# A change to a kernel

A Trainium2 kernel in raw Bass. Each change is traced through the code before it is run; then its result is given, and at the end why.

## The inputs

The reference program's inputs, by name, type and shape:

~~~text
L0_attn_a_x: float32 [4, 2048, 512]
L0_attn_a_Wq: float32 [512, 1024]
L0_attn_a_Wk: float32 [512, 1024]
L0_attn_a_Wv: float32 [512, 1024]
L0_attn_a_Wo: float32 [1024, 512]
L0_attn_a_bo: float32 [512]
L0_attn_b_q_w: float32 [512, 512]
L0_attn_b_k_w: float32 [512, 512]
L0_attn_b_v_w: float32 [512, 512]
L0_attn_b_Wq: float32 [16, 16, 32]
L0_attn_b_Wk: float32 [16, 16, 32]
L0_attn_b_g_w: float32 [256, 512]
L0_attn_b_g_b: float32 [256]
L0_attn_b_base_decay_logits: float32 [16, 16]
L0_attn_b_out_w: float32 [512, 512]
L0_attn_b_out_b: float32 [512]
L0_attn_b_ln_g: float32 [512]
L0_attn_b_ln_b: float32 [512]
L0_ffn_rhs: float32 [512, 512]
~~~

## The kernel

This version passes the check below. Parts that the changes do not touch are left out, as marked.

~~~python
from contextlib import ExitStack
import numpy as np
import concourse.bass as bass
from concourse import mybir
F32 = mybir.dt.float32
F16 = mybir.dt.float16
BF16 = mybir.dt.bfloat16
U32 = mybir.dt.uint32
ALU = mybir.AluOpType
ACT = mybir.ActivationFunctionType
AX_X = mybir.AxisListType.X
ABSMAX = bass.bass_isa.ReduceOp.absmax
P = 128
BATCH, SEQ, D = 4, 2048, 512
KD = D // P
T = 256
C = T // P
TILES = BATCH * SEQ // T
PER_SEQ = SEQ // T
HA, DA = 16, 64
PAIRS = HA // 2
VA = DA + 1
GROUPS = [(0, 1, 2), (3, 4, 5), (6, 7)]
INNER_A = HA * DA
KA = INNER_A // P
EPS_A = 0.001
HB, DB, R = 16, 32, 16
BB = HB * DB // P
HPB = HB // BB
MID = 64
LN_EPS = 1e-5
INT8_MAX = 127.0
MAGIC = 1.5 * 2.0 ** 23
PREPARE = ([("norm_a", c) for c in range(C)] + [("xT_a", c) for c in range(C)]
           + [("v_a", c, g) for c in range(C) for g in range(2)])
FINISH = [(n, 1, c) for c in range(C) for n in ("norm_f", "qT_f", "mm_f")]
BODY = [("norm_f", 1, 0), ("qk_a", 0), ("qk_a", 1), ("qk_a", 2), ("norm_f", 1, 1), ("qk_a", 3), ("qk_a", 4),
        ("qT_f", 1, 0), ("qk_a", 5), ("mm_f", 1, 0), ("bias_a", 0), ("qT_f", 1, 1), ("qk_a", 6), ("mm_f", 1, 1),
        ("bias_a", 1), ("kt_a", 0, 0), ("s_a", 0, 0, 0), ("s_a", 0, 0, 1), ("qk_a", 7),
        ("kt_a", 0, 1), ("s_a", 0, 1, 0), ("s_a", 0, 1, 1),
        ("o_a", 0, 0), ("s_a", 0, 2, 0), ("s_a", 0, 2, 1), ("u_a", 0, 0), ("o_a", 0, 1), ("u_a", 0, 1),
        ("o_a", 0, 2), ("u_a", 0, 2),
        ("kt_a", 1, 0), ("s_a", 1, 0, 0), ("s_a", 1, 0, 1), ("kt_a", 1, 1), ("aT_a", 0, 0), ("aT_a", 0, 1),
        ("s_a", 1, 1, 0), ("s_a", 1, 1, 1), ("norm_a", 0), ("o_a", 1, 0), ("wo_a", 0), ("norm_f", 0, 0),
        ("s_a", 1, 2, 0), ("s_a", 1, 2, 1), ("xT_a", 0), ("u_a", 1, 0), ("o_a", 1, 1), ("u_a", 1, 1),
        ("norm_a", 1), ("qT_f", 0, 0), ("o_a", 1, 2), ("mm_f", 0, 0), ("u_a", 1, 2), ("keep_a",),
        ("aT_a", 1, 0), ("v_a", 0, 0), ("aT_a", 1, 1), ("norm_b", 0), ("wo_a", 1), ("xT_b", 0), ("xT_a", 1),
        ("norm_f", 0, 1), ("v_a", 0, 1), ("v_b", 0), ("g_b", 0), ("v_a", 1, 0), ("qT_f", 0, 1), ("v_a", 1, 1),
        ("mm_f", 0, 1), ("norm_b", 1),
        ("q_b", 0), ("q_b", 1), ("k_b", 0), ("k_b", 1), ("xT_b", 1),
        ("q2_b", 0), ("q2_b", 1), ("k2_b", 0), ("qr_b", 0), ("k2_b", 1), ("qr_b", 1), ("g_b", 1), ("kr_b", 0),
        ("v_b", 1), ("kT_b", 0), ("kr_b", 1), ("s_b", 0, 0), ("s_b", 0, 1), ("s_b", 0, 2), ("s_b", 0, 3),
        ("kT_b", 1), ("y_b", 0, 0), ("y_b", 0, 1), ("u_b", 0), ("s_b", 1, 0), ("s_b", 1, 1), ("out_b", 0), ("s_b", 1, 2), ("s_b", 1, 3), ("norm_o", 0),
        ("y_b", 1, 0), ("y_b", 1, 1), ("u_b", 1), ("out_b", 1), ("norm_o", 1)]
FIRST = [s for s in BODY if s not in FINISH]
LAST = [s for s in BODY if s not in PREPARE]
NO_BANK = ("norm_a", "norm_f", "norm_b", "norm_o", "keep_a", "bias_a", "q2_b", "k2_b")
BANKS = 8
SETUP_UNITS = 25
def units(order):
    return [s for s in order if s[0] not in NO_BANK]
USES = len(units(BODY)) // BANKS
assert len(units(BODY)) % BANKS == 0
LEAD = [(PREPARE, -1, SETUP_UNITS), (FIRST, 0, SETUP_UNITS + len(units(PREPARE)))]
LOOP_UNITS = LEAD[1][2] + len(units(FIRST))
TAIL = [(LAST, TILES - 1, LOOP_UNITS + (TILES - 2) * len(units(BODY)))]
TAIL.append((FINISH, TILES, TAIL[0][2] + len(units(LAST))))
def hybrid_kernel(nc, x, Wq, Wk, Wv, Wo, bo, q_w, k_w, v_w, Wqr, Wkr, g_w, g_b, logits, out_w, out_b, ln_g, ln_b,
                  rhs, tables, out):
    ctx = ExitStack()
    with ctx:
        def sb(name, shape, dt=F32):
            return ctx.enter_context(nc.sbuf_tensor(name, shape, dt))
        def sem(name):
            return ctx.enter_context(nc.semaphore(name))
        wa = {n: (sb(f"w{n}_hi", [P, KD, INNER_A], F16), sb(f"w{n}_lo", [P, KD, INNER_A], F16)) for n in "qkv"}
        wo = (sb("wo_hi", [P, KA, D], F16), sb("wo_lo", [P, KA, D], F16))
        wb = {n: (sb(f"wb{n}_hi", [P, KD, D], F16), sb(f"wb{n}_lo", [P, KD, D], F16)) for n in "qkv"}
        wg = (sb("wg_hi", [P, KD, HB * R], F16), sb("wg_lo", [P, KD, HB * R], F16))
        wout = sb("wout", [P, KD, D])
        rhs_q = sb("rhs_q", [P, KD, D], BF16)
        rankq = sb("rankq", [P, 2, BB, P])
        rankk = sb("rankk", [P, 2, BB, HPB * R])
        scale = sb("scale", [P, 8])
        unscale = sb("unscale", [P, 8])
        SQ, SK, SV, SO, SBQ, SBK, SBV, SBG = range(8)
        eps_q = sb("eps_q", [P, 1])
        eps_k = sb("eps_k", [P, 1])
        unscale_vo = sb("unscale_vo", [P, 1])
        ident = sb("ident", [P, P])
        ident_b = sb("ident_b", [P, P], BF16)
        causal = sb("causal", [P, P])
        bo_row = sb("bo_row", [P, D])
        outb_row = sb("outb_row", [P, D])
        lng_row = sb("lng_row", [P, D])
        lnb_row = sb("lnb_row", [P, D])
        gb_row = sb("gb_row", [P, HB * R])
        rs_row = sb("rs_row", [P, D])
        q_decay = sb("q_decay", [P, BB, P])
        k_decay = sb("k_decay", [P, HB * R])
        blocks = sb("blocks", [P, P])
        decay128 = sb("decay128", [P, BB])
        eps = sb("eps", [P, 1])
        carrier = sb("carrier", [P, 1])
        zero = sb("zero", [P, 1])
        half = sb("half", [P, 1])
        xin = sb("xin", [P, C, D])
# ... lines 108 to 112 left out
        xh = sb("xh", [P, C, D])
        xaT_hi = sb("xaT_hi", [P, KD, T], F16)
        xaT_lo = sb("xaT_lo", [P, KD, T], F16)
        xT_hi = sb("xT_hi", [P, KD, T], F16)
# ... lines 117 to 129 left out
        state_b = sb("state_b", [P, BB, P])
        recip_d = sb("recip_d", [P, len(GROUPS), 6])
        region = sb("region", [P, 9248])
        def part(at, *shape):
            n = int(np.prod(shape))
            names = "abcd"[:len(shape)]
            return region[:, at:at + n].rearrange(f"p ({' '.join(names)}) -> p {' '.join(names)}",
                                                  **dict(zip(names, shape)))
        def halves(at, *shape):
            n = int(np.prod(shape)) // 2
            return region[:, at:at + n].bitcast(F16).rearrange("p (k t) -> p k t", k=shape[0])
        qk = part(0, PAIRS, 2, T)
        va = part(4096, C, HA, VA)
# ... lines 143 to 166 left out
        ps = [ctx.enter_context(nc.psum_tensor(f"bank{i}", [P, 512], F32)) for i in range(BANKS)]
        full = [sem(f"bank{i}_full") for i in range(BANKS)]
        empty = [sem(f"bank{i}_empty") for i in range(BANKS)]
        hi_done = {n: sem(f"hi_done_{n}") for n in ("xT_a", "aT_a0", "aT_a1", "xT_b")}
        stat = {n: sem(f"stats_{n}") for n in ("a", "f0", "f1", "b", "o")}
        mv = {n: sem(f"mean_var_{n}") for n in ("a", "f0", "f1", "b", "o")}
# ... lines 173 to 183 left out
        out_ready = sem("out_ready")
        rd = [sem(f"recip_d{g}") for g in range(len(GROUPS))]
        kept_a = sem("state_a_kept")
        gate_ready = sem("gate_ready")
# ... lines 188 to 217 left out
        def after_setup(eng):
            for n in ready:
                eng.wait_ge(ready[n], 1)
        class Tile:
# ... lines 222 to 239 left out
            def take(self, *step):
                u = self.taken[self.unit[step] % BANKS] = self.unit[step]
                if u >= BANKS:
                    self.eng.wait_ge(empty[u % BANKS], self.use[u // BANKS])
                return ps[u % BANKS], full[u % BANKS]
            def bank(self, *step):
                u = self.unit[step]
                return ps[u % BANKS], full[u % BANKS]
            def read(self, *step):
                u = self.unit[step]
                self.eng.wait_ge(full[u % BANKS], self.use[u // BANKS + 1])
                return ps[u % BANKS], empty[u % BANKS]
            def done(self, *step):
                u = self.unit[step]
                if self.taken.get(u % BANKS, u) > u:
                    return
                self.eng.wait_ge(empty[u % BANKS], self.use[u // BANKS + 1])
        def run(eng, steps_of):
            def walk(t, order):
                steps = steps_of(t)
                for name, *at in order:
                    if name in steps:
                        steps[name](*at)
            for order, t, base in LEAD:
                walk(Tile(eng, order, t, base), order)
            with eng.Fori(1, TILES - 1) as it:
                walk(Tile(eng, BODY, it, LOOP_UNITS, True), BODY)
            for order, t, base in TAIL:
                walk(Tile(eng, order, t, base), order)
        NAT = [("q", Wq, SQ), ("k", Wk, SK), ("v", Wv, SV), ("o", Wo, SO)]
        TRN = [("bq", q_w, SBQ), ("bk", k_w, SBK), ("bv", v_w, SBV), ("g", g_w, SBG), ("out", out_w, None)]
        parts = {"q": wa["q"], "k": wa["k"], "v": wa["v"], "o": wo, "bq": wb["q"], "bk": wb["k"], "bv": wb["v"],
                 "g": wg}
        TASKS = NAT + TRN + [("rhs", rhs, None)]
        block = ctx.enter_context(nc.Block())
        @block.sync
        def _(sp):
            for row, src in ((bo_row, bo), (outb_row, out_b), (lng_row, ln_g), (lnb_row, ln_b), (gb_row, g_b)):
                sp.dma_start(row[:, :], src.rearrange("(a n) -> a n", a=1).to_broadcast([P, src.shape[0]]))\
                    .then_inc(s_row, 16)
# ... lines 280 to 296 left out
            def load_x(t):
                sp.dma_start(xin[:, :, :], x[t].rearrange("(c p) d -> p c d", p=P)).then_inc(x_loaded, 16)
            def load_table(t):
                sp.dma_start(table[:, :], tables[t]).then_inc(table_loaded, 16)
            def store(t, counts):
                for c in range(C):
                    sp.wait_ge(out_ready, counts[c])
                    sp.dma_start(out[t][c * P:(c + 1) * P, :], ffn[:, c, :]).then_inc(out_free[c], 16)
            def next_loads(t, counts, after):
                sp.wait_ge(xhat["a"], counts[1])
                sp.wait_ge(xbias, counts[1])
                load_x(t)
                sp.wait_ge(x3_ready, counts[1])
                sp.wait_ge(b_ready, after)
                load_table(t)
# ... lines 312 to 326 left out
        def _(pool):
# ... lines 328 to 359 left out
            def steps_of(t):
                def inverse_std(n, c, counts):
                    pool.wait_ge(mv[n], counts[c])
                    pool.tensor_tensor(var_eps[:, c:c + 1], mean_var[:, c, 1:2], eps[:, :], ALU.add)\
                        .then_inc(ve[n], 1)
                    pool.wait_ge(ve[n], counts[c])
                    pool.tensor_tensor(rstd[:, c:c + 1], var_eps[:, c:c + 1], half[:, :], ALU.pow)\
                        .then_inc(rs[n], 1)
                def norm_a(c):
                    inverse_std("a", c, t.next)
                def bias_a(c):
                    if not t.first:
                        pool.wait_ge(out_ready, t.prev[c])
                    pool.wait_ge(x_loaded, t.dmas)
                    pool.tensor_tensor(xw[:, c, :], xin[:, c, :], bo_row[:, :], ALU.add).then_inc(xbias, 1)
                def keep_a():
                    t.done("u_a", 1, 2)
                    pool.wait_ge(table_loaded, t.dmas)
                    for g in range(2):
                        h = slice(g * PAIRS // 2, (g + 1) * PAIRS // 2)
                        pool.tensor_tensor(state_a[:, h, :], state_a[:, h, :],
                                           keep[:, :, None].to_broadcast([P, PAIRS // 2, 2 * VA]), ALU.mult)\
                            .then_inc(kept_a, 1)
                def norm_f(w, c):
                    inverse_std(f"f{w}", c, t.prev if w else t.chunk)
                def mm_f(w, c):
                    t.done("mm_f", w, c)
                    if w == 0:
                        pool.tensor_tensor(xw[:, c, :], xw[:, c, :], xh[:, c, :], ALU.add).then_inc(x2_ready, 1)
                    else:
                        pool.wait_ge(x3_ready, t.prev[c])
                        pool.tensor_tensor(ffn[:, c, :], xw[:, c, :], ffn[:, c, :], ALU.add).then_inc(out_ready, 1)
                def norm_b(c):
                    inverse_std("b", c, t.chunk)
                def xT_b(c):
                    t.read("xT_b", c)
                    pool.tensor_tensor(xh[:, c, :], xh[:, c, :], outb_row[:, :], ALU.add).then_inc(xh_bias, 1)
                def g_b(c):
                    pool.wait_ge(gate_ready, t.chunk[c])
                    pool.tensor_tensor(gate[:, c, :], gate[:, c, :], k_decay[:, :], ALU.mult)\
                        .then_inc(gate_k_ready, 1)
                def qr_b(i):
                    if i == 1:
                        t.read("qr_b", 1)
                        for c in range(C):
                            z = zero[:, :, None].to_broadcast([P, HB, DB - R])
                            pool.tensor_tensor(khat[:, c, :, R:DB], z, z, ALU.add).then_inc(pads_zero, 1)
                def u_b(c):
                    t.done("u_b", c)
                    pool.wait_ge(b_ready, t.chunk[c])
                    pool.tensor_tensor(state_b[:, :, :], state_b[:, :, :], u_tmp, ALU.add).then_inc(b_added, 1)
# ... lines 411 to 415 left out
                    else:
                        decay.then_inc(b_decayed, 1)
                        pool.wait_ge(b_decayed, t.tiles)
                        pool.tensor_tensor(state_b[:, :, :], state_b[:, :, :],
                                           keep[:, :, None].to_broadcast([P, BB, P]), ALU.mult)\
                            .then_inc(b_ready, 1)
                def norm_o(c):
                    inverse_std("o", c, t.chunk)
                    pool.wait_ge(xhat["o"], t.chunk[c])
                    pool.tensor_tensor(xh[:, c, :], xh[:, c, :], lng_row[:, :], ALU.mult).then_inc(lg_done, 1)
                    pool.wait_ge(lg_done, t.chunk[c])
                    pool.tensor_tensor(xh[:, c, :], xh[:, c, :], lnb_row[:, :], ALU.add).then_inc(lb_done, 1)
                    pool.wait_ge(lb_done, t.chunk[c])
                    pool.tensor_tensor(xw[:, c, :], xw[:, c, :], xh[:, c, :], ALU.add).then_inc(x3_ready, 1)
                return dict(norm_a=norm_a, bias_a=bias_a, keep_a=keep_a, norm_f=norm_f, mm_f=mm_f, norm_b=norm_b,
                            xT_b=xT_b, g_b=g_b, qr_b=qr_b, u_b=u_b, norm_o=norm_o)
            run(pool, steps_of)
        @block.tensor
        def _(pe):
            def transposes(bank, src, n, id_):
                for i in range(n):
                    last = nc.tensor.transpose(bank[:, i * P:(i + 1) * P], src(i), id_)
                return last
            unit = [0]
            def take():
                u = unit[0]
                unit[0] += 1
                if u >= BANKS:
                    pe.wait_ge(empty[u % BANKS], u // BANKS)
                return ps[u % BANKS], full[u % BANKS]
            pe.wait_ge(s_pool, 10)
            pe.wait_ge(rank_ready, 1)
            for j in range(4):
                bank, f = take()
                transposes(bank, lambda b: rank_n[:, j, b, :], BB, ident[:, :]).then_inc(f, 1)
            pe.wait_ge(kdec_ready, 1)
            bank, f = take()
            transposes(bank, lambda b: k_decay_t[:, b, :], BB, ident[:, :]).then_inc(f, 1)
            for n, (name, src, slot) in enumerate(TASKS):
                if name not in ("bq", "bk", "bv", "g", "out"):
                    continue
                pe.wait_ge(s_load[n % 2], 16 * (n // 2 + 1))
                rows = src.shape[0] // P
                st = stage[n % 2][:, 0:rows * D].rearrange("p (k n) -> p k n", k=rows)
                for k in range(KD):
                    bank, f = take()
                    transposes(bank, lambda i: st[:, i, k * P:(k + 1) * P], rows, ident[:, :]).then_inc(f, 1)
            assert unit[0] == SETUP_UNITS
            after_setup(pe)
            def three_pass(o, a, b, first, last):
                nc.tensor.matmul(o, a[0], b[0], start=first, stop=False)
                nc.tensor.matmul(o, a[0], b[1], start=False, stop=False)
                return nc.tensor.matmul(o, a[1], b[0], start=False, stop=last)
            def steps_of(t):
                def x_part(k, s, hi=xT_hi, lo=xT_lo):
                    return hi[:, k, s], lo[:, k, s]
                def xa_part(k, s):
                    return x_part(k, s, xaT_hi, xaT_lo)
                def w_part(w, k, s):
                    return w[0][:, k, s], w[1][:, k, s]
                def tok(c):
                    return slice(c * P, (c + 1) * P)
                def xT_a(c):
                    bank, f = t.take("xT_a", c)
                    pe.wait_ge(xhat["a"], t.next[c])
                    transposes(bank, lambda k: ffn[:, c, k * P:(k + 1) * P], KD, ident[:, :]).then_inc(f, 1)
                def qk_a(m):
                    bank, f = t.take("qk_a", m)
                    for j, n in enumerate("qk"):
                        for k in range(KD):
                            last = three_pass(bank[:, j * T:(j + 1) * T], w_part(wa[n], k, tok(m)),
                                              xa_part(k, slice(0, T)), k == 0, k == KD - 1)
                    last.then_inc(f, 1)
                def v_a(c, g):
                    bank, f = t.take("v_a", c, g)
                    t.done("xT_a", c)
                    for k in range(KD):
                        last = three_pass(bank[:, :], xa_part(k, tok(c)), w_part(wa["v"], k, slice(g * 512, g * 512 + 512)),
                                          k == 0, k == KD - 1)
                    last.then_inc(f, 1)
                def kt_a(c, g):
                    bank, f = t.take("kt_a", c, g)
                    if c == 0:
                        t.done("qk_a", 4 * g + 3)
                    transposes(bank, lambda i: qk[:, 4 * g + i, 1, tok(c)], 4, ident[:, :]).then_inc(f, 1)
                def s_a(c, g, p):
                    bank, f = t.take("s_a", c, g, p)
                    h = slice(64 * p, 64 * p + 64)
                    for i, m in enumerate(GROUPS[g]):
                        last = nc.tensor.matmul(bank[:, i * P:(i + 1) * P], qk[h, m, 1, tok(c)], qk[h, m, 0, tok(c)],
                                                start=True, stop=True)
                    last.then_inc(f, 1)
                def o_a(c, g):
                    bank, f = t.take("o_a", c, g)
                    if c == 0:
                        pe.wait_ge(kept_a, t.chunk[1])
                    else:
                        t.done("u_a", 0, g)
                    for p in range(2):
                        t.done("s_a", c, g, p)
                    for i, m in enumerate(GROUPS[g]):
                        at = i * 2 * VA
                        nc.tensor.matmul(bank[:, at:at + 2 * VA], qk[:, m, 0, tok(c)], state_a[:, m, :],
                                         start=True, stop=False, skip_group_check=True)
                        for p in range(2):
                            last = nc.tensor.matmul(bank[:, at + p * VA:at + (p + 1) * VA],
                                                    scores[:, 2 * (g % 2) + p, i * P:(i + 1) * P],
                                                    va[:, c, 2 * m + p, :], start=False, stop=p == 1,
                                                    skip_group_check=True)
                    last.then_inc(f, 1)
                def u_a(c, g):
                    bank, f = t.take("u_a", c, g)
                    if g == 0:
                        t.done("kt_a", c, 0)
                        t.done("kt_a", c, 1)
                    for i, m in enumerate(GROUPS[g]):
                        last = nc.tensor.matmul(bank[:, i * 2 * VA:(i + 1) * 2 * VA], ktok[:, tok(m)],
                                                va[:, c, 2 * m:2 * m + 2, :].rearrange("p h e -> p (h e)"),
                                                start=True, stop=True)
                    last.then_inc(f, 1)
                def aT_a(c, g):
                    bank, f = t.take("aT_a", c, g)
                    t.done("o_a", c, 1 if g == 0 else 2)
                    transposes(bank, lambda i: attn[:, (4 * g + i) * P:(4 * g + i + 1) * P], 4, ident[:, :])\
                        .then_inc(f, 1)
                def wo_a(c):
                    bank, f = t.take("wo_a", c)
                    for g in range(2):
                        t.done("aT_a", c, g)
                    for k in range(KA):
                        last = three_pass(bank[:, :], (aT_hi[:, k, :], aT_lo[:, k, :]), w_part(wo, k, slice(0, D)),
                                          k == 0, k == KA - 1)
                    last.then_inc(f, 1)
                def qT_f(w, c):
                    bank, f = t.take("qT_f", w, c)
                    pe.wait_ge(quantised[w], (t.prev if w else t.chunk)[c])
                    transposes(bank[:, 0:256].bitcast(BF16), lambda k: xq[:, c, k * P:(k + 1) * P], KD,
                               ident_b[:, :]).then_inc(f, 1)
                def mm_f(w, c):
                    bank, f = t.take("mm_f", w, c)
                    t.done("qT_f", w, c)
                    for k in range(KD):
                        last = nc.tensor.matmul(bank[:, :], xqT[:, k, :], rhs_q[:, k, :], start=k == 0,
                                                stop=k == KD - 1)
                    last.then_inc(f, 1)
                def xT_b(c):
                    bank, f = t.take("xT_b", c)
                    pe.wait_ge(xhat["b"], t.chunk[c])
                    transposes(bank, lambda k: xh[:, c, k * P:(k + 1) * P], KD, ident[:, :]).then_inc(f, 1)
                def qk_b(n, i, c):
                    if c == 0:
                        bank, f = t.take(f"{n}_b", i)
                    else:
                        bank, f = t.bank(f"{n}_b", i)
                    t.done("xT_b", c)
                    for j in range(2):
                        for k in range(KD):
# ... lines 573 to 575 left out
                    if c > 0:
                        last.then_inc(f, 1)
                def v_b(c):
                    bank, f = t.take("v_b", c)
                    t.done("xT_b", c)
                    for k in range(KD):
                        last = three_pass(bank[:, :], x_part(k, tok(c)), w_part(wb["v"], k, slice(0, D)),
                                          k == 0, k == KD - 1)
                    last.then_inc(f, 1)
                def g_b(c):
                    bank, f = t.take("g_b", c)
                    t.done("xT_b", c)
                    for k in range(KD):
                        last = three_pass(bank[:, 0:HB * R], x_part(k, tok(c)), w_part(wg, k, slice(0, HB * R)),
                                          k == 0, k == KD - 1)
                    last.then_inc(f, 1)
                def kr_b(c):
                    bank, f = t.take("kr_b", c)
                    for i in range(2):
                        t.done("k_b", i)
                    for b in range(BB):
                        for j in range(2):
                            last = nc.tensor.matmul(
                                bank[:, b * 64:(b + 1) * 64], rot[:, 1, j, b, tok(c)],
                                rankk[:, j, b, :],
                                start=j == 0, stop=j == 1)
                    last.then_inc(f, 1)
                def qr_b(i):
                    bank, f = t.take("qr_b", i)
                    t.done("q_b", i)
                    for b in range(2):
                        for j in range(2):
                            last = nc.tensor.matmul(bank[:, b * T:(b + 1) * T], rankq[:, j, 2 * i + b, :],
                                                    rot[:, 0, j, 2 * i + b, :], start=j == 0, stop=j == 1)
                    last.then_inc(f, 1)
                def kT_b(c):
                    bank, f = t.take("kT_b", c)
                    t.done("kr_b", c)
                    pe.wait_ge(pads_zero, t.chunk[c])
                    transposes(bank, lambda b: khat[:, c, HPB * b:HPB * b + HPB, :].rearrange("p h e -> p (h e)"),
                               BB, ident[:, :]).then_inc(f, 1)
                def s_b(c, l):
                    bank, f = t.take("s_b", c, l)
                    if l == 0:
                        t.done("kT_b", c)
                        t.done("qr_b", 0)
                        t.done("qr_b", 1)
                    h = slice(32 * l, 32 * l + 32)
                    for b in range(BB):
                        last = nc.tensor.matmul(bank[:, b * P:(b + 1) * P], khT[h, c, b, :], qh[h, b, tok(c)],
                                                start=True, stop=True)
                    last.then_inc(f, 1)
                def y_b(c, i):
                    bank, f = t.take("y_b", c, i)
                    t.done("v_b", c)
                    pe.wait_ge(b_ready, t.chunk[c])
                    for j in range(2):
                        nc.tensor.matmul(bank[:, j * P:(j + 1) * P], state_b[:, 2 * i + j, :], qh[:, 2 * i + j, tok(c)],
                                         start=j == 0, stop=False, skip_group_check=True)
                    for l in range(HPB):
                        t.done("s_b", c, l)
                        for j in range(2):
                            b = 2 * i + j
# ... lines 639 to 643 left out
                def u_b(c):
                    bank, f = t.take("u_b", c)
                    for b in range(BB):
                        last = nc.tensor.matmul(bank[:, b * P:(b + 1) * P],
                                                khat[:, c, HPB * b:HPB * b + HPB, :].rearrange("p h e -> p (h e)"),
                                                vb[:, c, b * P:(b + 1) * P], start=True, stop=True)
                    last.then_inc(f, 1)
                def out_b(c):
                    bank, f = t.take("out_b", c)
                    for i in range(2):
                        t.done("y_b", c, i)
                    for k in range(KD):
                        last = nc.tensor.matmul(bank[:, :], yT[:, c, k, :], wout[:, k, :], start=k == 0,
                                                stop=k == KD - 1)
                    last.then_inc(f, 1)
                return dict(xT_a=xT_a, qk_a=qk_a, v_a=v_a, kt_a=kt_a, s_a=s_a, o_a=o_a, u_a=u_a, aT_a=aT_a,
                             wo_a=wo_a, qT_f=qT_f, mm_f=mm_f, xT_b=xT_b, q_b=lambda i: qk_b("q", i, 0),
                             q2_b=lambda i: qk_b("q", i, 1), k_b=lambda i: qk_b("k", i, 0),
                             k2_b=lambda i: qk_b("k", i, 1), v_b=v_b, g_b=g_b, kr_b=kr_b, qr_b=qr_b, kT_b=kT_b,
                             s_b=s_b, y_b=y_b, u_b=u_b, out_b=out_b)
            run(pe, steps_of)
        @block.scalar
        def _(act):
            act.wait_ge(s_zero, 2)
            act.wait_ge(s_logit, 16 * HPB)
            nc.scalar.activation(squares_i[:, 0, :], logit[:, :], ACT.Exp, scale=-1.0).then_inc(s_exp, 1)
            u = 5
            for n, (name, src, slot) in enumerate(TASKS):
                if slot is None:
                    continue
                act.wait_ge(wscale, slot + 1)
                s = scale[:, slot:slot + 1]
                if name in ("q", "k", "v", "o"):
                    rows = src.shape[0] // P
                    st = stage[n % 2][:, 0:rows * src.shape[1]].rearrange("p (k n) -> p k n", k=rows)
                    nc.scalar.activation(parts[name][0][:, :, :], st, ACT.Copy, scale=s).then_inc(w_hi, 1)
                else:
                    n_out = src.shape[0]
                    for k in range(KD):
                        act.wait_ge(full[u % BANKS], u // BANKS + 1)
                        nc.scalar.activation(parts[name][0][:, k, :], ps[u % BANKS][:, 0:n_out], ACT.Copy, scale=s)\
                            .then_inc(w_hi, 1)
                        u += 1
            act.wait_ge(w_hi, 4 + 4 * KD)
            nc.scalar.activation(row_scale[:, 0:1], ident[:, 0:1], ACT.Copy).then_inc(ready["act"], 1)
            after_setup(act)
            def steps_of(t):
                def xT(n, c, hi):
                    bank, _ = t.read(n, c)
                    nc.scalar.activation(hi[:, :, c * P:(c + 1) * P], bank[:, :].rearrange("p (k t) -> p k t", k=KD),
                                         ACT.Copy).then_inc(hi_done[n], 1)
                def v_a(c, g):
                    bank, e = t.read("v_a", c, g)
                    nc.scalar.activation(va[:, c, 8 * g:8 * g + 8, 0:DA], bank[:, :].rearrange("p (h e) -> p h e", h=8),
                                         ACT.Copy).then_inc(e, 1)
                def kt_a(c, g):
                    bank, e = t.read("kt_a", c, g)
                    nc.scalar.activation(ktok[:, g * 512:(g + 1) * 512], bank[:, :], ACT.Copy).then_inc(e, 1)
                def aT_a(c, g):
                    bank, _ = t.read("aT_a", c, g)
                    nc.scalar.activation(aT_hi[:, 4 * g:4 * g + 4, :], bank[:, :].rearrange("p (k t) -> p k t", k=4),
                                         ACT.Copy).then_inc(hi_done[f"aT_a{g}"], 1)
                def norm_f(w, c):
                    act.wait_ge(shifted[w], (t.prev if w else t.chunk)[c])
                    nc.scalar.activation(xq[:, c, :], xh[:, c, :], ACT.Copy, bias=-MAGIC).then_inc(quantised[w], 1)
                def qT_f(w, c):
                    bank, e = t.read("qT_f", w, c)
                    nc.scalar.activation(xqT[:, :, :].rearrange("p k t -> p (k t)"), bank[:, 0:256].bitcast(BF16),
                                         ACT.Copy).then_inc(e, 1)
                def v_b(c):
                    bank, e = t.read("v_b", c)
                    nc.scalar.activation(vb[:, c, :], bank[:, :], ACT.Copy, scale=unscale[:, SBV:SBV + 1])\
                        .then_inc(e, 1)
                def g_b(c):
                    t.done("g_b", c)
                    nc.scalar.activation(gate[:, c, :], gate[:, c, :], ACT.Sigmoid).then_inc(gate_ready, 1)
                def kT_b(c):
                    bank, e = t.read("kT_b", c)
                    nc.scalar.activation(khT[:, c, :, :].rearrange("p b s -> p (b s)"), bank[:, :], ACT.Copy)\
                        .then_inc(e, 1)
                def y_b(c, i):
                    bank, e = t.read("y_b", c, i)
                    nc.scalar.activation(yT[:, c, 2 * i:2 * i + 2, :].rearrange("p k t -> p (k t)"), bank[:, 0:2 * P],
                                         ACT.Copy).then_inc(e, 1)
                return dict(xT_a=lambda c: xT("xT_a", c, xaT_hi), v_a=v_a, kt_a=kt_a, aT_a=aT_a, norm_f=norm_f, qT_f=qT_f,
                            xT_b=lambda c: xT("xT_b", c, xT_hi), v_b=v_b, g_b=g_b, kT_b=kT_b, y_b=y_b)
            run(act, steps_of)
        @block.vector
        def _(dve):
            steps_done = [0]
            def link(ins):
                steps_done[0] += 1
                ins.then_inc(s_dve, 1)
                dve.wait_ge(s_dve, steps_done[0])
            def powers_of(table, squares):
                link(nc.vector.memset(table[:, :, 0:1], 1.0))
                for n in range(7):
                    w = 1 << n
                    link(nc.vector.tensor_tensor(table[:, :, w:2 * w], table[:, :, 0:w],
                                                 squares[:, n, :, None].to_broadcast([P, BB, w]), ALU.mult))
                    link(nc.vector.tensor_tensor(squares[:, n + 1, :], squares[:, n, :], squares[:, n, :], ALU.mult))
            dve.wait_ge(s_exp, 1)
            link(nc.vector.tensor_scalar(squares_i[:, 0, :], squares_i[:, 0, :], 1.0, None, ALU.add))
            link(nc.vector.reciprocal(squares_d[:, 0, :], squares_i[:, 0, :]))
            powers_of(pow_d, squares_d)
            powers_of(pow_i, squares_i)
            nc.vector.tensor_copy(decay128[:, :], squares_d[:, 7, :])
            nc.vector.tensor_tensor(q_decay[:, :, :], pow_d, squares_i[:, 6, :, None].to_broadcast([P, BB, P]), ALU.mult)
            nc.vector.tensor_tensor(k_decay_t, pow_i, squares_d[:, 6, :, None].to_broadcast([P, BB, P]), ALU.mult)\
                .then_inc(kdec_ready, 1)
            dve.wait_ge(s_rank, 16 * 2 * HPB)
            for j in (0, 2):
                w = rank_n[:, j, :, :].rearrange("p b (i two) -> p b i two", two=2)
                turned = rank_n[:, j + 1, :, :].rearrange("p b (i two) -> p b i two", two=2)
                nc.vector.tensor_copy(turned[:, :, :, 0], w[:, :, :, 1])
                last = nc.vector.tensor_scalar(turned[:, :, :, 1], w[:, :, :, 0], -1.0, None, ALU.mult)
            last.then_inc(rank_ready, 1)
            for j in range(4):
                dve.wait_ge(full[j], 1)
                if j < 2:
                    nc.vector.tensor_copy(rankq[:, j, :, :].rearrange("p b f -> p (b f)"), ps[j][:, :]).then_inc(empty[j], 1)
                else:
                    nc.vector.tensor_copy(rankk[:, j - 2, :, :].rearrange("p b (l r) -> p (b l) r", l=HPB),
                                          ps[j][:, :].rearrange("p (h r) -> p h r", h=HB)[:, :, 0:R])\
                        .then_inc(empty[j], 1)
            dve.wait_ge(full[4], 1)
            nc.vector.tensor_copy(k_decay[:, :].rearrange("p (h r) -> p h r", h=HB),
                                  ps[4][:, :].rearrange("p (h r) -> p h r", h=HB)[:, :, 0:R]).then_inc(empty[4], 1)
            nc.vector.tensor_copy(marks[:, 15:16], squares_d[:, 0, 0:1]).then_inc(kdec_used, 1)
            u, hi = 5, 0
            for n, (name, src, slot) in enumerate(TASKS):
                dve.wait_ge(s_load[n % 2], 16 * (n // 2 + 1))
                rows = src.shape[0] // P
                width = rows * src.shape[1]
                st = stage[n % 2][:, 0:width].rearrange("p (k n) -> p k n", k=rows)
# ... lines 779 to 827 left out
            def steps_of(t):
                def heads(v, n, w):
                    return v.rearrange("p (h w) -> p h w", h=n, w=w)
                def normalise(n, c, src, dst, counts):
                    nc.vector.bn_stats(stats[:, c, :], src).then_inc(stat[n], 1)
                    dve.wait_ge(stat[n], counts[c])
                    nc.vector.tensor_copy(carrier[:, :], eps[:, :])
                    nc.vector.bn_aggr(mean_var[:, c, :], stats[:, c, :]).then_inc(mv[n], 1)
                    dve.wait_ge(mv[n], counts[c])
                    dve.wait_ge(rs[n], counts[c])
                    nc.vector.tensor_scalar(dst, src, mean_var[:, c, 0:1], rstd[:, c:c + 1], ALU.subtract, ALU.mult)\
                        .then_inc(xhat[n], 1)
                def norm_a(c):
                    if c == 0:
                        dve.wait_ge(x_loaded, t.next_dmas)
                    dve.wait_ge(out_free[c], 16 if t.first else t.dmas)
                    normalise("a", c, xin[:, c, :], ffn[:, c, :], t.next)
                def low_part(n, c, hi, lo, counts):
                    bank, e = t.read(n, c)
                    dve.wait_ge(hi_done[n], counts[c])
                    s = slice(c * P, (c + 1) * P)
                    nc.vector.tensor_tensor(lo[:, :, s], heads(bank[:, :], KD, P), hi[:, :, s], ALU.subtract)\
                        .then_inc(e, 1)
                def qk_a(m):
                    bank, e = t.read("qk_a", m)
                    nc.vector.tensor_scalar(qk[:, m, 0, :], bank[:, 0:T], 0.0, eps_q[:, :], ALU.max, ALU.add)
                    nc.vector.tensor_scalar(qk[:, m, 1, :], bank[:, T:2 * T], 0.0, eps_k[:, :], ALU.max, ALU.add)\
                        .then_inc(e, 1)
                def s_a(c, g, p):
                    bank, e = t.read("s_a", c, g, p)
                    n = len(GROUPS[g])
                    nc.vector.tensor_tensor(heads(scores[:, 2 * (g % 2) + p, 0:n * P], n, P),
                                            heads(bank[:, 0:n * P], n, P),
                                            causal[:, None, :].to_broadcast([P, n, P]), ALU.mult).then_inc(e, 1)
                def o_a(c, g):
                    bank, e = t.read("o_a", c, g)
                    n = 2 * len(GROUPS[g])
                    o = heads(bank[:, 0:n * VA], n, VA)
                    nc.vector.reciprocal(recip_d[:, g, 0:n], o[:, :, DA]).then_inc(rd[g], 1)
                    dve.wait_ge(rd[g], t.chunk[c])
                    at = 2 * GROUPS[g][0] * DA
                    nc.vector.tensor_tensor(heads(attn[:, at:at + n * DA], n, DA), o[:, :, 0:DA],
                                            recip_d[:, g, 0:n, None].to_broadcast([P, n, DA]), ALU.mult).then_inc(e, 1)
                def u_a(c, g):
                    bank, e = t.read("u_a", c, g)
                    if c == 0:
                        dve.wait_ge(kept_a, t.chunk[1])
                    else:
                        t.done("u_a", 0, g)
                    n = len(GROUPS[g])
                    m = slice(GROUPS[g][0], GROUPS[g][0] + n)
                    u = heads(bank[:, 0:n * 2 * VA], n, 2 * VA)
                    for p in range(2):
                        h, w = slice(64 * p, 64 * p + 64), slice(p * VA, (p + 1) * VA)
                        last = nc.vector.tensor_tensor(state_a[h, m, w], u[h, :, w], state_a[h, m, w], ALU.add)
                    last.then_inc(e, 1)
                def aT_a(c, g):
                    bank, e = t.read("aT_a", c, g)
                    dve.wait_ge(hi_done[f"aT_a{g}"], t.chunk[c])
                    k = slice(4 * g, 4 * g + 4)
                    nc.vector.tensor_tensor(aT_lo[:, k, :], heads(bank[:, :], 4, P), aT_hi[:, k, :], ALU.subtract)\
                        .then_inc(e, 1)
                def wo_a(c):
                    bank, e = t.read("wo_a", c)
                    dve.wait_ge(xbias, t.chunk[c])
                    nc.vector.scalar_tensor_tensor(xw[:, c, :], bank[:, :], unscale_vo[:, :], xw[:, c, :],
                                                   ALU.mult, ALU.add).then_inc(e, 1)
                def norm_f(w, c):
                    counts = t.prev if w else t.chunk
                    if w == 0:
                        t.done("wo_a", c)
                    else:
                        dve.wait_ge(x3_ready, counts[c])
                    n, at = f"f{w}", slice(c, c + 1)
                    normalise(n, c, xw[:, c, :], xh[:, c, :], counts)
                    dve.wait_ge(xhat[n], counts[c])
                    nc.vector.tensor_reduce(amax[:, at], xh[:, c, :], AX_X, ALU.max, apply_absolute_value=True)\
                        .then_inc(am[w], 1)
                    dve.wait_ge(am[w], counts[c])
                    nc.vector.tensor_scalar(row_scale[:, at], amax[:, at], 1e-12, 1.0 / INT8_MAX, ALU.max, ALU.mult)\
                        .then_inc(rsc[w], 1)
                    dve.wait_ge(rsc[w], counts[c])
                    nc.vector.reciprocal(inv_scale[:, at], row_scale[:, at]).then_inc(isc[w], 1)
                    dve.wait_ge(isc[w], counts[c])
                    nc.vector.tensor_scalar(xh[:, c, :], xh[:, c, :], inv_scale[:, at], MAGIC, ALU.mult, ALU.add)\
                        .then_inc(shifted[w], 1)
                def mm_f(w, c):
                    bank, e = t.read("mm_f", w, c)
                    to = ffn if w else xh
                    if t.final:
                        dve.wait_ge(out_free[c], 16 * TILES)
                    nc.vector.scalar_tensor_tensor(to[:, c, :], bank[:, :], row_scale[:, c:c + 1], rs_row[:, :],
                                                   ALU.mult, ALU.mult).then_inc(e, 1)
                def norm_b(c):
                    dve.wait_ge(x2_ready, t.chunk[c])
                    normalise("b", c, xw[:, c, :], xh[:, c, :], t.chunk)
                def qk_b(n, i):
                    bank, e = t.read(f"{n}_b", i)
                    if n == "q" and i == 0:
                        dve.wait_ge(table_loaded, t.dmas)
                    b = slice(2 * i, 2 * i + 2)
                    for j, turn in enumerate((cos, sin)):
                        last = nc.vector.tensor_tensor(rot[:, "qk".index(n), j, b, :], heads(bank[:, :], 2, T),
                                                       turn[:, None, :].to_broadcast([P, 2, T]), ALU.mult)
                    last.then_inc(e, 1)
                def g_b(c):
                    bank, e = t.read("g_b", c)
                    nc.vector.scalar_tensor_tensor(gate[:, c, :], bank[:, 0:HB * R], unscale[:, SBG:SBG + 1],
                                                   gb_row[:, :], ALU.mult, ALU.add).then_inc(e, 1)
                def kr_b(c):
                    bank, e = t.read("kr_b", c)
                    dve.wait_ge(gate_k_ready, t.chunk[c])
                    nc.vector.tensor_tensor(khat[:, c, :, 0:R], heads(bank[:, 0:HB * R], HB, R),
                                            heads(gate[:, c, :], HB, R), ALU.mult).then_inc(e, 1)
                def qr_b(i):
                    bank, e = t.read("qr_b", i)
                    b = slice(2 * i, 2 * i + 2)
                    nc.vector.tensor_tensor(qh[:, b, :].rearrange("p b (c t) -> p b c t", c=C),
                                            bank[:, :].rearrange("p (b c t) -> p b c t", b=2, c=C),
                                            q_decay[:, b, None, :].to_broadcast([P, 2, C, P]), ALU.mult)\
                        .then_inc(e, 1)
                def s_b(c, l):
                    bank, e = t.read("s_b", c, l)
                    if c > 0 and l == 0:
                        t.read("y_b", c - 1, 1)
                    nc.vector.tensor_tensor(heads(scores[:, l, :], BB, P), heads(bank[:, :], BB, P),
                                            causal[:, None, :].to_broadcast([P, BB, P]), ALU.mult).then_inc(e, 1)
                def u_b(c):
                    bank, e = t.read("u_b", c)
                    nc.vector.tensor_tensor(u_tmp, heads(bank[:, :], BB, P),
                                            blocks[:, None, :].to_broadcast([P, BB, P]), ALU.mult).then_inc(e, 1)
                def out_b(c):
                    bank, e = t.read("out_b", c)
                    dve.wait_ge(xh_bias, t.chunk[c])
                    nc.vector.tensor_tensor(xh[:, c, :], bank[:, :], xh[:, c, :], ALU.add).then_inc(e, 1)
                def norm_o(c):
                    t.done("out_b", c)
                    normalise("o", c, xh[:, c, :], xh[:, c, :], t.chunk)
                return dict(norm_a=norm_a, xT_a=lambda c: low_part("xT_a", c, xaT_hi, xaT_lo, t.next), qk_a=qk_a, s_a=s_a, o_a=o_a, u_a=u_a,
                             aT_a=aT_a, wo_a=wo_a, norm_f=norm_f, mm_f=mm_f, norm_b=norm_b,
                             xT_b=lambda c: low_part("xT_b", c, xT_hi, xT_lo, t.chunk), q2_b=lambda i: qk_b("q", i),
                             k2_b=lambda i: qk_b("k", i), g_b=g_b, kr_b=kr_b, qr_b=qr_b, s_b=s_b, u_b=u_b,
                             out_b=out_b, norm_o=norm_o)
            run(dve, steps_of)
def rope_tables():
# ... lines 973 to 979 left out
    for t in range(TILES):
        tables[t, :, 0:T] = cos[:, t % PER_SEQ]
        tables[t, :, T:2 * T] = sin[:, t % PER_SEQ]
        if t % PER_SEQ == PER_SEQ - 1:
            tables[t, :, 2 * T] = 0.0
    return tables
_INS = ["L0_attn_a_x", "L0_attn_a_Wq", "L0_attn_a_Wk", "L0_attn_a_Wv", "L0_attn_a_Wo", "L0_attn_a_bo",
        "L0_attn_b_q_w", "L0_attn_b_k_w", "L0_attn_b_v_w", "L0_attn_b_Wq", "L0_attn_b_Wk", "L0_attn_b_g_w",
        "L0_attn_b_g_b", "L0_attn_b_base_decay_logits", "L0_attn_b_out_w", "L0_attn_b_out_b", "L0_attn_b_ln_g",
        "L0_attn_b_ln_b", "L0_ffn_rhs"]
def kernel(**inputs):
# ... lines 991 to 994 left out
    for name in _INS:
# ... lines 996 to 999 left out
        args.append(nc.dram_tensor(f"in_{name}", a.shape, mybir.dt.from_np(a.dtype), kind="ExternalInput").ap())
    arrays["in_tables"] = rope_tables()
    args.append(nc.dram_tensor("in_tables", arrays["in_tables"].shape, F32, kind="ExternalInput").ap())
    out = nc.dram_tensor("out_0", (TILES, T, D), F32, kind="ExternalOutput").ap()
    hybrid_kernel(nc, *args, out)
    r = run_bass_kernel_spmd(nc, [arrays], core_ids=[0])
    return r.results[0]["out_0"].reshape(BATCH, SEQ, D)
~~~

## The check

Each version is built for the chip and then run in the instruction-level simulator with its race detector on. The run must end, and the outputs must be finite and agree with the reference within bounds. A version can fail by a data race, a semaphore race, a deadlock, NaN or inf, wrong values, a read of memory that it has not written, or a refusal by the build. The simulator fills memory that was never written with NaN and refuses most reads of bytes that still belong to an earlier tile. The race detector takes semaphore waits and drains, with what follows from them, as order. Queue order serves between TensorE's matmuls and transposes, except in the row-tile case below; on another engine it does not order a compute instruction's write after an earlier compute instruction's read, whatever the distance. It also counts as data races, when nothing orders them, two engines on one PSUM bank and 32-partition quadrant, reads included; two matmuls from different row tiles of one tiling mode into one bank and quadrant; and two Pool instructions in which different Q7 cores both read or both write the same 16 partitions, the cores being counted from each operand's start partition. A wait on an engine's compute instruction covers its earlier compute instructions. Most reads of SBUF or PSUM bytes last written under another tensor's name are refused, padding included.

## Change 1, to the kernel above

~~~diff
--- before.py
+++ after.py
@@ -33,19 +33,20 @@
 MAGIC = 1.5 * 2.0 ** 23
 PREPARE = ([("norm_a", c) for c in range(C)] + [("xT_a", c) for c in range(C)]
            + [("v_a", c, g) for c in range(C) for g in range(2)])
-FINISH = [(n, 1, c) for c in range(C) for n in ("norm_f", "qT_f", "mm_f")]
-BODY = [("norm_f", 1, 0), ("qk_a", 0), ("qk_a", 1), ("qk_a", 2), ("norm_f", 1, 1), ("qk_a", 3), ("qk_a", 4),
-        ("qT_f", 1, 0), ("qk_a", 5), ("mm_f", 1, 0), ("bias_a", 0), ("qT_f", 1, 1), ("qk_a", 6), ("mm_f", 1, 1),
+FINISH = [(n, 1, c) for c in range(C) for n in ("norm_f", "round_f", "qT_f", "mm_f")]
+BODY = [("norm_f", 1, 0), ("qk_a", 0), ("qk_a", 1), ("qk_a", 2), ("norm_f", 1, 1), ("round_f", 1, 0), ("qk_a", 3),
+        ("qT_f", 1, 0), ("qk_a", 4), ("mm_f", 1, 0), ("bias_a", 0), ("round_f", 1, 1), ("qk_a", 5), ("qT_f", 1, 1), ("qk_a", 6),
+        ("mm_f", 1, 1),
         ("bias_a", 1), ("kt_a", 0, 0), ("s_a", 0, 0, 0), ("s_a", 0, 0, 1), ("qk_a", 7),
-        ("kt_a", 0, 1), ("s_a", 0, 1, 0), ("s_a", 0, 1, 1),
+        ("s_a", 0, 1, 0), ("s_a", 0, 1, 1), ("kt_a", 0, 1),
         ("o_a", 0, 0), ("s_a", 0, 2, 0), ("s_a", 0, 2, 1), ("u_a", 0, 0), ("o_a", 0, 1), ("u_a", 0, 1),
         ("o_a", 0, 2), ("u_a", 0, 2),
         ("kt_a", 1, 0), ("s_a", 1, 0, 0), ("s_a", 1, 0, 1), ("kt_a", 1, 1), ("aT_a", 0, 0), ("aT_a", 0, 1),
-        ("s_a", 1, 1, 0), ("s_a", 1, 1, 1), ("norm_a", 0), ("o_a", 1, 0), ("wo_a", 0), ("norm_f", 0, 0),
-        ("s_a", 1, 2, 0), ("s_a", 1, 2, 1), ("xT_a", 0), ("u_a", 1, 0), ("o_a", 1, 1), ("u_a", 1, 1),
-        ("norm_a", 1), ("qT_f", 0, 0), ("o_a", 1, 2), ("mm_f", 0, 0), ("u_a", 1, 2), ("keep_a",),
-        ("aT_a", 1, 0), ("v_a", 0, 0), ("aT_a", 1, 1), ("norm_b", 0), ("wo_a", 1), ("xT_b", 0), ("xT_a", 1),
-        ("norm_f", 0, 1), ("v_a", 0, 1), ("v_b", 0), ("g_b", 0), ("v_a", 1, 0), ("qT_f", 0, 1), ("v_a", 1, 1),
+        ("s_a", 1, 1, 0), ("s_a", 1, 1, 1), ("norm_a", 0), ("o_a", 1, 0), ("wo_a", 0), ("norm_f", 0, 0), ("round_f", 0, 0),
+        ("s_a", 1, 2, 0), ("s_a", 1, 2, 1), ("xT_a", 0), ("o_a", 1, 1), ("u_a", 1, 0), ("u_a", 1, 1),
+        ("norm_a", 1), ("o_a", 1, 2), ("u_a", 1, 2), ("keep_a",), ("qT_f", 0, 0),
+        ("aT_a", 1, 0), ("v_a", 0, 0), ("mm_f", 0, 0), ("aT_a", 1, 1), ("v_a", 0, 1), ("norm_b", 0), ("wo_a", 1), ("xT_b", 0), ("xT_a", 1),
+        ("norm_f", 0, 1), ("round_f", 0, 1), ("v_b", 0), ("g_b", 0), ("v_a", 1, 0), ("qT_f", 0, 1), ("v_a", 1, 1),
         ("mm_f", 0, 1), ("norm_b", 1),
         ("q_b", 0), ("q_b", 1), ("k_b", 0), ("k_b", 1), ("xT_b", 1),
         ("q2_b", 0), ("q2_b", 1), ("k2_b", 0), ("qr_b", 0), ("k2_b", 1), ("qr_b", 1), ("g_b", 1), ("kr_b", 0),
@@ -54,7 +55,7 @@
         ("y_b", 1, 0), ("y_b", 1, 1), ("u_b", 1), ("out_b", 1), ("norm_o", 1)]
 FIRST = [s for s in BODY if s not in FINISH]
 LAST = [s for s in BODY if s not in PREPARE]
-NO_BANK = ("norm_a", "norm_f", "norm_b", "norm_o", "keep_a", "bias_a", "q2_b", "k2_b")
+NO_BANK = ("norm_a", "norm_f", "round_f", "norm_b", "norm_o", "keep_a", "bias_a", "q2_b", "k2_b")
 BANKS = 8
 SETUP_UNITS = 25
 def units(order):
@@ -500,6 +501,8 @@
                     transposes(bank, lambda i: qk[:, 4 * g + i, 1, tok(c)], 4, ident[:, :]).then_inc(f, 1)
                 def s_a(c, g, p):
                     bank, f = t.take("s_a", c, g, p)
+                    if c == 0:
+                        t.done("qk_a", GROUPS[g][-1])
                     h = slice(64 * p, 64 * p + 64)
                     for i, m in enumerate(GROUPS[g]):
                         last = nc.tensor.matmul(bank[:, i * P:(i + 1) * P], qk[h, m, 1, tok(c)], qk[h, m, 0, tok(c)],
@@ -703,7 +706,7 @@
                     bank, _ = t.read("aT_a", c, g)
                     nc.scalar.activation(aT_hi[:, 4 * g:4 * g + 4, :], bank[:, :].rearrange("p (k t) -> p k t", k=4),
                                          ACT.Copy).then_inc(hi_done[f"aT_a{g}"], 1)
-                def norm_f(w, c):
+                def round_f(w, c):
                     act.wait_ge(shifted[w], (t.prev if w else t.chunk)[c])
                     nc.scalar.activation(xq[:, c, :], xh[:, c, :], ACT.Copy, bias=-MAGIC).then_inc(quantised[w], 1)
                 def qT_f(w, c):
@@ -725,7 +728,7 @@
                     bank, e = t.read("y_b", c, i)
                     nc.scalar.activation(yT[:, c, 2 * i:2 * i + 2, :].rearrange("p k t -> p (k t)"), bank[:, 0:2 * P],
                                          ACT.Copy).then_inc(e, 1)
-                return dict(xT_a=lambda c: xT("xT_a", c, xaT_hi), v_a=v_a, kt_a=kt_a, aT_a=aT_a, norm_f=norm_f, qT_f=qT_f,
+                return dict(xT_a=lambda c: xT("xT_a", c, xaT_hi), v_a=v_a, kt_a=kt_a, aT_a=aT_a, round_f=round_f, qT_f=qT_f,
                             xT_b=lambda c: xT("xT_b", c, xT_hi), v_b=v_b, g_b=g_b, kT_b=kT_b, y_b=y_b)
             run(act, steps_of)
         @block.vector
~~~

### Trace

1. Hunks, in order.
 - FINISH gains `("round_f", 1, c)` between norm_f and qT_f.
 - BODY gains round_f four times. It puts s_a(0,1,*) ahead of kt_a(0,1), o_a(1,1) ahead of u_a(1,0), and qT_f(0,0) and mm_f(0,0) behind keep_a. v_a(0,1) moves forward past norm_b(0), wo_a(1), xT_b(0), xT_a(1) and norm_f(0,1). qk_a, qT_f and mm_f are interleaved anew.
 - NO_BANK gains round_f.
 - TensorE's s_a gains `t.done("qk_a", GROUPS[g][-1])` for c == 0.
 - ScalarE's norm_f is renamed round_f, and its dict entry follows. Among the buffers touched: xh, xq, xqT, qk, scores, ktok, va, state_a. Among the semaphores touched: shifted, quantised, full, empty.

2. Unit counts. round_f is in NO_BANK, so `units(order)` still holds the same bank steps, only permuted. USES and the `% BANKS == 0` assertion keep their values. FIRST drops FINISH steps, so round_f(1,c) is absent from tile 0, where no previous tile exists. LAST drops only PREPARE steps. The final FINISH pass has round_f before qT_f, so `quantised[1]` gets its increment there too. The steps before q_b(0) are the same set, so q_b's long-held bank keeps its number and its q2_b partner.

3. Is each round_f executed exactly once, and only on ScalarE? VectorE and Pool keep norm_f and have no round_f key; ScalarE has round_f and no norm_f key. `if name in steps` filters the rest. Each norm_f in BODY has one round_f after it: (1,0), (1,1), (0,0), (0,1). The `shifted` and `quantised` counts stay one per chunk.

4. xq and xh around the later rounding. round_f(1,0) reads xh[:,0] after `act.wait_ge(shifted[w], ...)`. In between, VectorE runs norm_f(1,1), which writes xh[:,1] only. The next VectorE write of xh[:,0] is norm_f(0,0), which comes after mm_f(1,0)'s read. That read needs the `full` of a matmul that followed `t.done("qT_f", w, c)`, a ScalarE increment issued after round_f. ScalarE's write of xq[:,0] in round_f(0,0) follows its own `t.read("qT_f", 1, 0)`, so the earlier transposes have finished. The same chain holds for chunk 1 and for the next tile.

5. xqT is a single buffer. The new orders are qT_f(1,0), mm_f(1,0), qT_f(1,1), mm_f(1,1), then qT_f(0,0), mm_f(0,0), qT_f(0,1), mm_f(0,1). ScalarE's write for the next qT_f waits on a transpose issued after the previous mm_f. The Trainium skill's TensorE page states that matmuls start and complete in program order, so that `full` covers the read. row_scale[:, c] is rewritten by VectorE only after mm_f of the same c has read it, with semaphore waits on that engine in between.

6. s_a(0,1,*) ahead of kt_a(0,1). Earlier, kt_a(0,1)'s `t.done("qk_a", 7)` covered qk for pairs 3 to 5; that cover is now behind. Does anything else hold the reads back? Numbering from the start of BODY: qk_a 0 to 3 are units 0 to 3, qT_f(1,0) 4, qk_a(4) 5, mm_f(1,0) 6, qk_a(5) 7, qT_f(1,1) 8, qk_a(6) 9, mm_f(1,1) 10, kt_a(0,0) 11, s_a(0,0,*) 12 and 13, qk_a(7) 14, s_a(0,1,*) 15 and 16, kt_a(0,1) 17. For g = 0 the new done concerns unit 2. Unit 10 has already taken that bank, so done returns, and that take had waited for the same `empty` value. For g = 1 it concerns unit 7, and s_a(0,1,0), unit 15, took the same bank with the wait. For g = 2, unit 14 is waited for directly, as kt_a(0,1) already did. VectorE's increment on qk_a(5) covers pairs 3 and 4. In the loop and in LAST the base shifts all units alike, so these differences of 8 stay.

7. Could the new done hang? It waits for VectorE's qk_a step, which lies earlier in the list and depends on nothing from s_a. It waits with ge on a value that this unit's reader supplies, and the next increment of that bank needs TensorE's later take. No cycle and no ambiguous increment.

8. scores. Slots are `2 * (g % 2) + p`. s_a(0,1) writes slots 2 and 3, last read by the previous tile's y_b matmuls, which precede it on TensorE. s_a(1,2) reuses slots 0 and 1 after o_a(1,0), still earlier in the list. The two p halves go to separate banks, so the two row tiles of one s_a(c, g) do not share a bank.

9. u_a(1,0) behind o_a(1,1). VectorE's u_a(1,0) writes pairs 0 to 2 of state_a; o_a(1,1) reads pairs 3 to 5. o_a(1,0) precedes u_a(1,0) on TensorE, so `full` protects its read. keep_a still waits for `t.done("u_a", 1, 2)`, the last VectorE state update, and its increments serve `pe.wait_ge(kept_a, t.chunk[1])`. On Pool, mm_f(0,0) now follows keep_a; keep_a does not need x2_ready, and norm_b(0), which does, still comes later. ktok is overwritten for chunk 1 only after u_a(0,2), and kt_a(0,1) precedes u_a(0,0).

10. v_a(0,1) earlier. It reads xaT of chunk 0, guarded by `t.done("xT_a", c)`, and xT_a(1) writes the other token half. ScalarE overwrites va[:,0,8:16,0:DA], read by o_a(0,*) and u_a(0,*), all earlier on TensorE. Might another view in `region` be alive there? The layout lines are left out. The visible write skips column DA, so the ones column has to survive every tile, which speaks against a buffer laid over va.

11. Deadlock over the whole list. Pool, TensorE, ScalarE and VectorE walk one list. round_f waits for an earlier norm_f; qT_f for an earlier round_f; mm_f for its qT_f; aT_a(1,g) for o_a(1,1) or o_a(1,2), both earlier. A take waits for the unit eight back, whose reader is its own step, or q2_b or k2_b in the untouched stretch. Pool's norm order is unchanged, so the rstd and mean_var handshakes with VectorE keep their sequence.

12. Bank conflicts. Each bank still passes through take, read and done. xT_a and aT_a have two readers, ordered by hi_done. Renumbering changes which physical bank a step gets, not the protocol.

13. Weighing. No fault was found that any schedule would meet. The riskiest new access is TensorE's read of qk pairs 3 to 5 in s_a(0,1,*), closed by `t.done("qk_a", GROUPS[g][-1])` together with the wait in take. The remaining doubt is the unprinted region layout. The forecast is a pass.

Verdict before the run: it passes the check (chance of passing: 90 in 100).

### Result

The version passed the check.

## Why change 1 passed

A near version failed with a data race:

~~~text
RaceCondition: Single-core race (core 0)
READ(region) without proper synchronization with prior op WRITE(region) which is DVE instruction #144, but this READ is only synchronized with DVE instructions through #143.
Prior Instruction I-4288 : DVE TensorScalarPtr wait:S[bank3_full]>=5 out=[dt.float32@region_set+2048:[[9248, 128], [1, 256]]] in=[dt.float32@bank3_set:[[512, 128], [1, 256]], 0, dt.float32@eps_q_set:[[1, 128], [1, 1]]] op0=AluOpType.max reverse0=False op1=AluOpType.add reverse1=False apply_transpose=False is_tensor_scalar_addr=False is_scalar_tensor_tensor=False is_tensor_tensor_scan=False negate_second_output=False 
[cut]
~~~

From that version to this one:

~~~diff
--- before.py
+++ after.py
@@ -502,4 +502,6 @@
                 def s_a(c, g, p):
                     bank, f = t.take("s_a", c, g, p)
+                    if c == 0:
+                        t.done("qk_a", GROUPS[g][-1])
                     h = slice(64 * p, 64 * p + 64)
                     for i, m in enumerate(GROUPS[g]):
~~~

The easiest place to break is tile 0. There the `FIRST` list has no `qT_f(1,*)` or `mm_f(1,*)`, and `s_a(0,1,*)` now precedes `kt_a(0,1)`, whose `t.done("qk_a", 4 * g + 3)` used to cover pairs 3 to 5.

The base is 25 + 6 = 31. `qk_a(3)` is unit 34 (bank 2), `qk_a(4)` unit 35 (bank 3), `qk_a(5)` unit 36 (bank 4) and `s_a(0,1,0)` unit 42 (bank 2). Its `take` therefore waits only for VectorE's release of `qk_a(3)`, while its matmuls read pairs 3, 4 and 5.

The near version lacks only `t.done("qk_a", GROUPS[g][-1])`. Its message names a VectorE write at `region_set+2048`, which is 4 × 512 and so pair 4's q half, fed by bank3 with `bank3_full>=5`, and 35 // 8 + 1 = 5. The reader is not printed; it is likely `s_a(0,1,0)`, since "only synchronized with DVE instructions through #143" fits the end of `qk_a(3)`.

With the line, `done` for unit 36 finds bank 4 not retaken and waits for its `empty`. The check's rule that a wait on an engine's compute instruction covers its earlier compute instructions then orders pairs 3 and 4 too.

On a chip. No chip run of this version is shown, and a pass in the simulator leaves that open.

The trace in hindsight. The forecast was right. Step 6 decided it: it picked the moved read and, with step 13, named the added `done`. Its numbers hold for `BODY`, where `s_a(0,1,0)` (15) retakes the bank of `qk_a(5)` (7), so `take` alone suffices.

It closed with "In the loop and in LAST the base shifts all units alike" and never counted `FIRST`. There the positions are 11 and 5, the retaken bank is that of `qk_a(3)`, and only the new line protects the read.

Step 10 rested on left-out region lines, inferring from the ones column; the pass settles that doubt for the simulator only.

To carry over. When steps are reordered so that a read precedes the step whose wait covered it, recount bank reuse in the shortened first-tile list as well as in the loop body. A wait gained through bank reuse in one list may be missing in the other.
